# A change to a kernel

A Trainium2 kernel in raw Bass. Each change is traced through the code before it is run; then its result is given, and at the end why.

## The inputs

From the reference program:

~~~python
kernel_name = 'mk_adj_ffn_d1_adj_r2_18bb9a'
~~~

The reference program's inputs, by name, type and shape:

~~~text
x: float32 [2048, 128]
adj: float32 [2048, 2048]
L0_gnn_gcn_w: float32 [128, 128]
L0_gnn_gcn_b: float32 [128]
L0_gnn_ln_g: float32 [128]
L0_gnn_ln_b: float32 [128]
L0_gnn_w_in: float32 [128, 512]
L0_gnn_conv_w: float32 [256, 4]
L0_gnn_conv_b: float32 [256]
L0_gnn_w_xp: float32 [256, 40]
L0_gnn_w_dt: float32 [8, 256]
L0_gnn_b_dt: float32 [256]
L0_gnn_A_log: float32 [256, 16]
L0_gnn_D_skip: float32 [256]
L0_gnn_w_out: float32 [256, 128]
L0_ffn_router_w: float32 [8, 128]
L0_ffn_w1: float32 [8, 341, 128]
L0_ffn_w2: float32 [8, 128, 341]
L0_ffn_w3: float32 [8, 341, 128]
~~~

## The kernel

This version passes the check below. Parts that the changes do not touch are left out, as marked.

~~~python
from contextlib import ExitStack
import concourse.bass as bass
from concourse import mybir
F32 = mybir.dt.float32
BF16 = mybir.dt.bfloat16
U32 = mybir.dt.uint32
ALU = mybir.AluOpType
ACT = mybir.ActivationFunctionType
P = 128
L = 2048
D = 128
DI = 256
HALVES = DI // P
NS = 16
RANK = 8
TAPS = 4
E = 8
HID = 341
EPS = 1e-5
T = 512
CHUNKS = L // T
J = T // P
JT = L // P
PIECE = 4
PIECES = JT // PIECE
HT = [128, 128, HID - 256]
STEPS = E * len(HT)
BC0 = 32
PRE = TAPS - 1
OWN_ALONE = (2, 4, 6, 8, 10, 12, 13, 14, 15)
OWN_BESIDE = (13, 14, 15)
def first(k):
    return isinstance(k, int) and k == 0
def last(k):
    return isinstance(k, int) and k == CHUNKS - 1
def own_states(k):
    return OWN_ALONE if first(k) else OWN_BESIDE
def shared(n_own):
    return NS - n_own - 1
def adds_before(k):
    return 0 if first(k) else shared(len(OWN_ALONE)) + (k - 1) * shared(len(OWN_BESIDE))
def own_before(k):
    return 0 if first(k) else len(OWN_ALONE) + 1 + (k - 1) * (len(OWN_BESIDE) + 1)
SPARE_USERS = ("graph_g", "graph_turn", "x", "z", "xp", "dt", "gate_x")
AFTER = {"u": ("x", 1), "graph_rows": ("graph_g", 0)}
STATE_PIECES = {"decay": -4, "row_b": -4, "drive": -4, "row_c": 1, "scan": 5, "weigh": 10, "keep": 15, "add": 25}
BESIDE = {
    "skip": (15,), "z": (30, 40), "w_out": (0,), "norm": (6,), "x_turn": (10,), "route": (20,),
    "x": (60, 70), "u": (86,), "xp": (90,), "dt": (100, 106), "soft": (120, 126),
    "gated": tuple(21 + 12 * e for e in range(E)), "gate_x": tuple(26 + 13 * e for e in range(E)), "ffn_open": (31,),
    "step": tuple(35 + s * 4.7 for s in range(STEPS)), "ffn_close": (146,), "ffn_out": (151,),
}
ALONE = {
    "skip": (15,), "z": (30, 40),
    "x": (70, 80), "u": (96,), "xp": (100,), "dt": (110, 116), "soft": (130, 136),
}
STAGE_A = {
    1: {"graph_z": (0,), "graph_g": (3,), "graph_rows": (6,), "graph_norm": (16,), "graph_turn": (18,)},
    2: {"graph": (17, 27, 37, 47), "graph_z": (51,), "graph_g": (54,), "graph_rows": (56,), "graph_norm": (66,), "graph_turn": (68,)},
    3: {"graph": (67, 77, 87, 97), "graph_z": (101,), "graph_g": (104,), "graph_rows": (106,), "graph_norm": (116,), "graph_turn": (118,)},
}
SHIFT = {"pe": {}, "act": {}, "dve": {}, "pool": {}}
OF_FORMER = ("w_out", "norm", "x_turn", "route", "gated", "gate_x", "ffn_open", "step", "ffn_close", "ffn_out")
OF_THIS = ("skip", "z")
def opening():
    kinds = [("graph", 0, 0), ("graph", 1, 0), ("graph", 2, 0), ("graph", 3, 0), ("graph_z", 0, 0), ("graph_g", 0, 0),
             ("graph", 0, 1), ("graph", 1, 1), ("graph_rows", 0, 0), ("graph_norm", 0, 0), ("graph_turn", 0, 0),
             ("x", 0, 0), ("x", 1, 0), ("graph", 2, 1), ("u", 0, 0), ("xp", 0, 0), ("graph", 3, 1), ("dt", 0, 0), ("dt", 1, 0),
             ("soft", 0, 0), ("soft", 1, 0), ("turn_over", 0, 0), ("decay", 0, 0), ("row_b", 0, 0), ("drive", 0, 0)]
    return kinds
def closing(c):
    kinds = [("w_out", 0), ("norm", 0), ("x_turn", 0), ("route", 0), ("gated", 0), ("gated", 1), ("gate_x", 0), ("ffn_open", 0)]
    for s in range(STEPS):
        e = s // len(HT) + 1
        if s % len(HT) == 0 and e < E:
            if e + 1 < E:
                kinds.append(("gated", e + 1))
            kinds.append(("gate_x", e))
        kinds.append(("step", s))
    return [(what, i, c) for what, i in kinds + [("ffn_close", 0), ("ffn_out", 0)]]
def phase(engine, k, c, m):
    timed = []
    for what, at in STATE_PIECES.items():
        for i in range(NS):
            if 10 * i + at < 0:
                if m is not None:
                    timed.append((153, what, i, m))
            else:
                timed.append((10 * i + at, what, i, k))
    if m is not None:
        timed.append((151, "turn_over", 0, m))
    timed.append((170, "gate_y", 0, k))
    for what, times in (ALONE if c is None else BESIDE).items():
        chunk = c if what in OF_FORMER else k if what in OF_THIS else m
        if chunk is not None:
            timed += [(at, what, i, chunk) for i, at in enumerate(times)]
    if c is None:
        for chunk, table in STAGE_A.items():
            timed += [(at, what, i, chunk) for what, times in table.items() for i, at in enumerate(times)]
    timed = [(at + SHIFT[engine].get(what, 0), n, what, i, chunk) for n, (at, what, i, chunk) in enumerate(timed)]
    return [(what, i, chunk) for _, _, what, i, chunk in sorted(timed, key=lambda piece: piece[:2])]
def numbered(order, spare_order, before):
    held = {piece: n for n, piece in enumerate(piece for piece in spare_order if piece[0] in SPARE_USERS)}
    out = []
    for what, i, chunk in order:
        if what in SPARE_USERS:
            n = held[what, i, chunk]
        elif what == "step":
            n = held["gate_x", i // len(HT), chunk] + 1
        elif what in AFTER:
            n = held[AFTER[what] + (chunk,)] + 1
        else:
            n = 0
        out.append((what, i, chunk, before + n))
    return out
def spares(order):
    return sum(piece[0] in SPARE_USERS for piece in order)
def program(engine):
    head = {e: opening() + phase(e, 0, None, 1) for e in ("pe", engine)}
    body = {e: phase(e, "k", "c", "m") for e in ("pe", engine)}
    tail = {e: phase(e, CHUNKS - 1, CHUNKS - 2, None) + closing(CHUNKS - 1) for e in ("pe", engine)}
    per_head, per_body = spares(head["pe"]), spares(body["pe"])
    def loop(c):
        chunk = {"c": c, "k": c + 1, "m": c + 2}
        return [(what, i, chunk[role], held + per_body * c) for what, i, role, held in numbered(body[engine], body["pe"], per_head)]
    return (numbered(head[engine], head["pe"], 0), loop,
            numbered(tail[engine], tail["pe"], per_head + per_body * (CHUNKS - 2)))
def build_kernel(nc, A, out):
    with ExitStack() as ctx:
        def sb(name, shape, dt=F32):
            return ctx.enter_context(nc.sbuf_tensor(name, shape, dt))
        def sem(name):
            return ctx.enter_context(nc.semaphore(name))
        def bank(name):
            return ctx.enter_context(nc.psum_tensor(name, [P, T], F32))
# ... lines 136 to 140 left out
        gated = sb("gated", [P, 2, J, D])
# ... lines 142 to 144 left out
        out_sb = sb("out_sb", [P, T])
# ... lines 146 to 162 left out
        w_out = sb("w_out", [P, HALVES, D])
# ... lines 164 to 169 left out
        pick = sb("pick", [P, 2 * NS], BF16)
# ... lines 171 to 175 left out
        mv1 = sb("mv1", [P, JT, 2])
        ve1 = sb("ve1", [P, JT])
        rs1 = sb("rs1", [P, JT])
# ... lines 179 to 187 left out
        def x_t(k):
            return h_t[:, bass.ds(k * T, T)]
# ... lines 190 to 201 left out
        low = xh
        rest = xh[:, 0, :]
# ... lines 204 to 206 left out
        decay = sb("decay", [P, 2, HALVES, T])
        drive = sb("drive", [P, 2, HALVES, T])
# ... lines 209 to 216 left out
        mv2 = sb("mv2", [P, J, 2])
        ve2 = sb("ve2", [P, J])
        rs2 = sb("rs2", [P, J])
# ... lines 220 to 234 left out
        C_ROW = bank("C_ROW")
        B_ROW = bank("B_ROW")
        SPARE = bank("SPARE")
        H1 = [bank(f"H1_{i}") for i in range(2)]
        H3 = [bank(f"H3_{i}") for i in range(2)]
        OUT = bank("OUT")
# ... lines 241 to 246 left out
        out_dma = sem("out_dma")
# ... lines 248 to 258 left out
        dve_mvg = sem("dve_mvg")
        pool_r1 = sem("pool_r1")
        dve_xn1 = sem("dve_xn1")
        dve_ffn_w = sem("dve_ffn_w")
        dve_c = sem("dve_c")
        dve_halved = sem("dve_halved")
        pool_c2 = sem("pool_c2")
        act_c = sem("act_c")
        pool_c = sem("pool_c")
        pe_x = sem("pe_x")
        pe_z = sem("pe_z")
        spare_read = sem("spare_read")
        act_xth = sem("act_xth")
        act_zth = sem("act_zth")
        dve_u = sem("dve_u")
        pool_stack = sem("pool_stack")
        pool_sz = sem("pool_sz")
        pe_xp = sem("pe_xp")
        pe_dt = sem("pe_dt")
        act_pre = sem("act_pre")
        act_ew = sem("act_ew")
        act_low = sem("act_low")
        act_ln = sem("act_ln")
        dve_dt = sem("dve_dt")
        dve_dtu = sem("dve_dtu")
        pe_B = sem("pe_B")
# ... lines 285 to 288 left out
        dve_stack = sem("dve_stack")
# ... lines 290 to 298 left out
        pool_r2 = sem("pool_r2")
# ... lines 300 to 317 left out
        act_out = sem("act_out")
        def over(ap, shape):
            return ap.broadcast_to(shape)
# ... lines 321 to 344 left out
        def _(sp):
            def load_x(q):
                rows = slice(q * PIECE, (q + 1) * PIECE)
                sp.dma_start(xn[:, rows, :], A["x"][:, rows, :]).then_inc(ld_x[q], 16)
            def load_piece(i):
                k, q = divmod(i, PIECES)
                if i >= 2:
                    sp.wait_ge(pe_adj, i - 1)
                sp.dma_start(adj_sb[:, i % 2], A["adj"][k, :, q * PIECE:(q + 1) * PIECE, :]).then_inc(ld_adj[i % 2], 16)
            def load_res(k):
                if not first(k):
                    sp.wait_ge(dve_x2, k)
                sp.dma_start(x_res[:], A["x"][:, bass.ds(k * J, J), :]).then_inc(ld_res, 16)
            def store(k):
                sp.wait_ge(act_out, k + 1)
                sp.dma_start(out[:, bass.ds(k * T, T)], out_sb[:]).then_inc(out_dma, 16)
            load_x(0)
            load_x(1)
            load_piece(0)
            load_x(2)
            load_x(3)
            load_piece(1)
            for dst, src in small_loads:
                sp.dma_start(dst, src).then_inc(ld_cst, 16)
            load_piece(2)
            load_piece(3)
            for dst, src in w_loads:
                sp.dma_start(dst, src).then_inc(ld_w, 16)
            for i in range(PIECES, 2 * PIECES + 2):
                load_piece(i)
            load_res(0)
            for dst, src in ffn_loads:
                sp.dma_start(dst, src).then_inc(ld_ffn, 16)
            for i in range(2 * PIECES + 2, CHUNKS * PIECES):
                load_piece(i)
            with sp.Fori(0, CHUNKS - 2) as c:
                load_res(c + 1)
                store(c)
            load_res(CHUNKS - 1)
            store(CHUNKS - 2)
            store(CHUNKS - 1)
            sp.wait_ge(out_dma, 16 * CHUNKS)
        @block.tensor
        def _(pe):
            head, loop, tail = program("pe")
            def piece(what, i, k, held):
                if what in SPARE_USERS and not (isinstance(held, int) and held == 0):
                    pe.wait_ge(spare_read, held)
# ... lines 393 to 402 left out
                elif what == "graph_g":
                    if first(k):
                        pe.wait_ge(ld_cst, 16 * len(small_loads))
                    pe.wait_ge(act_z, k + 1)
                    for j in range(J):
# ... lines 408 to 414 left out
                elif what == "x":
                    if first(k) and i == 0:
                        pe.wait_ge(ld_w, 16 * len(w_loads))
                        pe.wait_ge(dve_prep, 1)
                    for tap in range(TAPS):
                        mm = pe.matmul(SPARE[:], w_tap[:, tap, i * P:(i + 1) * P], h_t[:, bass.ds(k * T + tap, T)],
                                       start=(tap == 0), stop=(tap == TAPS - 1))
                    mm.then_inc(pe_x, 1)
                elif what == "z":
                    pe.matmul(SPARE[:], w_in[:, DI + i * P:DI + (i + 1) * P], h_t[:, bass.ds(k * T + PRE, T)],
                              start=True, stop=True).then_inc(pe_z, 1)
                elif what == "xp":
                    pe.wait_ge(dve_u, k + 1)
                    for h in range(HALVES):
                        mm = pe.matmul(SPARE[:], w_xp[:, h, :], u[:, h, :], start=(h == 0), stop=(h == HALVES - 1))
                    mm.then_inc(pe_xp, 1)
                elif what == "dt":
                    pe.matmul(SPARE[:], w_dt[:, i * P:(i + 1) * P], xps[0:RANK, :], start=True, stop=True).then_inc(pe_dt, 1)
                elif what == "row_b":
                    if i == 0:
                        pe.wait_ge(dve_stack, k + 1)
                    if not first(k) or i >= 1:
                        pe.wait_ge(act_B, k * NS + i)
                    pe.matmul(B_ROW[:], over(pick[:, i:i + 1], [P, P]), stack[:], start=True, stop=True).then_inc(pe_B, 1)
                elif what == "row_c":
                    if not first(k) or i >= 1:
                        pe.wait_ge(dve_prod, k * NS + i)
                    pe.matmul(C_ROW[:], over(pick[:, NS + i:NS + i + 1], [P, P]), stack[:], start=True, stop=True).then_inc(pe_C, 1)
                elif what == "w_out":
                    pe.wait_ge(dve_yg, k + 1)
                    for j in range(J):
                        for h in range(HALVES):
# ... lines 447 to 459 left out
                elif what == "gate_x":
                    pe.wait_ge(pool_gated, k * E + i + 1)
                    for j in range(J):
                        mm = pe.transpose(SPARE[:, j * P:(j + 1) * P], gated[:, i % 2, j, :], ident[:])
                    mm.then_inc(pe_gt, 1)
                elif what == "ffn_open":
                    pe.wait_ge(act_z, CHUNKS)
                    pe.wait_ge(dve_x2, k + 1)
                    pe.wait_ge(act_xt, k + 1)
                    for j in range(J):
                        mm = pe.matmul(OUT[:, j * P:(j + 1) * P], x2[:, j, :], ident[:], start=(j == 0), stop=False,
                                       skip_group_check=True)
                    mm.then_inc(pe_x2, 1)
                    pe.wait_ge(dve_lg, k + 1)
                elif what == "step":
                    e, m = divmod(i, len(HT))
                    M = HT[m]
                    col = e * HID + m * P
                    if i >= 2:
                        pe.wait_ge(dve_a1, k * STEPS + i - 1)
                    pe.matmul(H1[i % 2][0:M, :], w1[:, col:col + M], x_t(k), start=True, stop=True).then_inc(pe_h1, 1)
                    if m == 0:
                        pe.wait_ge(spare_read, held)
                    if i >= 2:
                        pe.wait_ge(dve_hid, k * STEPS + i - 1)
                    pe.matmul(H3[i % 2][0:M, :], w3[:, col:col + M], gx[:, e % 4, :], start=True, stop=True).then_inc(pe_h3, 1)
                    if i >= 2:
# ... lines 487 to 490 left out
            def down(i, c):
                e, m = divmod(i, len(HT))
                pe.wait_ge(dve_hid, c * STEPS + i + 1)
                pe.matmul(OUT[:], w2[0:HT[m], m, e, :], hid[0:HT[m], i % 3, :], start=False, stop=(i == STEPS - 1),
                          skip_group_check=True).then_inc(pe_w2, 1)
            for p in head:
                piece(*p)
            pe.wait_ge(ld_ffn, 16 * len(ffn_loads))
            pe.wait_ge(dve_ffn_w, 1)
            with pe.Fori(0, CHUNKS - 2) as c:
# ... lines 501 to 505 left out
        def _(act):
            head, loop, tail = program("act")
            def piece(what, i, k, held):
# ... lines 509 to 520 left out
                    act.activation(h_t[:, bass.ds(PRE + k * T, T)], SPARE[:], ACT.Identity, scale=ln_g[:], bias=ln_b[:])\
                       .then_inc(spare_read, 1)
                elif what == "x":
                    if first(k):
                        act.wait_ge(dve_prep, 1)
                    act.wait_ge(pe_x, 2 * k + i + 1)
                    act.activation(xh[:, i, :], SPARE[:], ACT.Identity, bias=conv_bh[:, i:i + 1]).then_inc(spare_read, 1)
                elif what == "u":
                    act.wait_ge(spare_read, held)
                    act.activation(xth[:], xh[:], ACT.Tanh).then_inc(act_xth, 1)
                elif what == "z":
                    act.wait_ge(pe_z, 2 * k + i + 1)
                    act.copy(zh[:, i, :], SPARE[:]).then_inc(spare_read, 1)
                    if i == HALVES - 1:
                        act.wait_ge(spare_read, held + 1)
                        act.activation(zth[:], zh[:], ACT.Tanh).then_inc(act_zth, 1)
                elif what == "xp":
                    act.wait_ge(pe_xp, k + 1)
                    act.copy(xps[:], SPARE[:]).then_inc(spare_read, 1)
                elif what == "dt":
                    if i == 0 and not first(k):
                        act.wait_ge(pool_sz, k)
                    act.wait_ge(pe_dt, 2 * k + i + 1)
                    act.activation(pre[:, i, :], SPARE[:], ACT.Identity, bias=b_dt[:, i:i + 1]).then_inc(spare_read, 1)
                    if i == HALVES - 1:
# ... lines 546 to 549 left out
                        act.wait_ge(act_ew, k + 1)
                        act.wait_ge(pool_stack, k + 1)
                        act.activation(low[:], ew[:], ACT.Identity, bias=1.0).then_inc(act_low, 1)
                        act.wait_ge(act_low, k + 1)
                        act.activation(ln1p[:], low[:], ACT.Ln).then_inc(act_ln, 1)
                elif what == "decay":
                    if i == 0:
                        act.wait_ge(dve_dt, k + 1)
                    if not first(k) or i >= 2:
                        act.wait_ge(dve_scan, 2 * (k * NS + i - 1))
                    for h in range(HALVES):
                        act.activation(decay[:, i % 2, h, :], dt_[:, h, :], ACT.Exp, scale=a_neg[:, h, i:i + 1]).then_inc(act_decay, 1)
                elif what == "row_b":
                    act.wait_ge(pe_B, k * NS + i + 1)
                    if not first(k) or i >= 2:
                        act.wait_ge(pool_drive, k * NS + i - 1)
                    act.copy(b_row[:, i % 2, :], B_ROW[:]).then_inc(act_B, 1)
                elif what == "keep":
                    act.wait_ge(dve_scan, 2 * (k * NS + i + 1))
                    act.copy(state[:, i, :], hs[:, i % 2, :, T - 1]).then_inc(act_keep, 1)
                elif what == "skip":
                    if not first(k):
                        act.wait_ge(dve_yg, k)
                    for h in range(HALVES):
                        act.activation(yown[:, h, :], u[:, h, :], ACT.Identity, scale=d_skip[:, h:h + 1]).then_inc(act_skip, 1)
                elif what == "x_turn":
                    act.wait_ge(pe_xt, k + 1)
                    act.copy(x_now[:], H3[0][:]).then_inc(act_now, 1)
# ... lines 578 to 581 left out
                elif what == "gate_x":
                    act.wait_ge(pe_gt, k * E + i + 1)
                    if i >= 4:
                        act.wait_ge(pe_h3, k * STEPS + len(HT) * (i - 3))
                    act.copy(gx[:, i % 4, :], SPARE[:]).then_inc(spare_read, 1)
                elif what == "step":
                    M = HT[i % len(HT)]
                    act.wait_ge(pe_h1, k * STEPS + i + 1)
                    if i >= 4:
                        act.wait_ge(dve_hid, k * STEPS + i - 3)
                    act.activation(th[0:M, i % 4, :], H1[i % 2][0:M, :], ACT.Tanh).then_inc(act_th, 1)
                elif what == "ffn_out":
                    act.wait_ge(pe_w2, (k + 1) * STEPS)
                    act.copy(out_sb[:], OUT[:]).then_inc(act_out, 1)
            act.wait_ge(ld_cst, 16 * len(small_loads))
            act.activation(a_exp[:], a_log[:], ACT.Exp).then_inc(act_a, 1)
            for p in head:
                piece(*p)
            with act.Fori(0, CHUNKS - 2) as c:
                for p in loop(c):
                    piece(*p)
                act.wait_ge(out_dma, 16 * (c + 1))
            for p in tail:
                if p[0] == "w_out" and p[2] == CHUNKS - 1:
                    act.wait_ge(out_dma, 16 * (CHUNKS - 1))
                piece(*p)
        @block.vector
        def _(dve):
            head, loop, tail = program("dve")
            def row_stats(rows, stats, mv, own_stats, k, done):
                for j in range(J):
                    bn = dve.bn_stats(stats[:, j, :], rows[:, j, :])
                bn.then_inc(own_stats, 1)
                for j in range(J):
                    dve.wait_ge(ld_x[0], 16)
                    dve.wait_ge(own_stats, k + 1)
                    bn = dve.bn_aggr(mv[:, j, :], stats[:, j, :])
                bn.then_inc(done, 1)
            def norm_rows(dst, rows, mv, rs, tiles, done):
                for j in range(tiles):
                    last = dve.tensor_scalar(dst[:, j, :], rows[:, j, :], mv[:, j, 0:1], rs[:, j:j + 1], ALU.subtract, ALU.mult)
                last.then_inc(done, 1)
            def piece(what, i, k, held):
                if what == "graph_rows":
                    dve.wait_ge(spare_read, held)
                    dve.tensor_tensor(g_pre[:], g_pre[:],
                                      over(gcn_b[:].unsqueeze(1), [P, J, D]), ALU.add).then_inc(dve_g, 1)
                    dve.wait_ge(dve_g, k + 1)
                    dve.tensor_scalar(g_act[:], g_pre[:], 0.0, None, ALU.max).then_inc(own_relu, 1)
                    dve.wait_ge(own_relu, k + 1)
                    row_stats(g_act, statsg, mvg, own_gs, k, dve_mvg)
# ... lines 633 to 635 left out
                elif what == "u":
                    dve.wait_ge(act_xth, k + 1)
                    if not first(k):
                        dve.wait_ge(act_skip, 2 * k)
                    dve.scalar_tensor_tensor(u[:], xth[:], 1.0, xh[:], ALU.add, ALU.mult).then_inc(dve_u, 1)
                elif what == "soft":
                    if i == 0:
# ... lines 643 to 648 left out
                elif what == "turn_over":
                    dve.wait_ge(own_s, 2 * k + 2)
                    if not first(k):
                        dve.wait_ge(act_decay, 2 * k * NS)
                    dve.scalar_tensor_tensor(dt_[:], pre[:], 0.0, low[:], ALU.max, ALU.add).then_inc(dve_dt, 1)
                    if not first(k):
                        dve.wait_ge(pe_C, k * NS)
                    dve.tensor_copy(stack[:], stack_next[:]).then_inc(dve_stack, 1)
                    dve.wait_ge(dve_dt, k + 1)
                    if not first(k):
                        dve.wait_ge(pool_drive, k * NS)
# ... lines 660 to 694 left out
                elif what == "step":
                    M = HT[i % len(HT)]
# ... lines 697 to 703 left out
            def hidden(i, k):
                M = HT[i % len(HT)]
                dve.wait_ge(dve_a1, k * STEPS + i + 1)
                dve.wait_ge(pe_h3, k * STEPS + i + 1)
                if i >= 3:
                    dve.wait_ge(pe_w2, k * STEPS + i - 2)
                dve.tensor_tensor(hid[0:M, i % 3, :], th[0:M, i % 4, :], H3[i % 2][0:M, :], ALU.mult).then_inc(dve_hid, 1)
# ... lines 711 to 732 left out
            def own_add(i, k):
                own = own_states(k)
                nth = own.index(i)
                dve.wait_ge(dve_prod, k * NS + i + 1)
                if nth == 0:
                    dve.wait_ge(act_skip, 2 * (k + 1))
                else:
                    dve.wait_ge(own_y, own_before(k) + nth + (i == NS - 1))
                dve.tensor_tensor(yown[:], yown[:], ptmp[:], ALU.add).then_inc(own_y, 1)
            def route(k):
                n = [0]
                def own(ins):
                    n[0] += 1
                    ins.then_inc(own_r, 1)
                    dve.wait_ge(own_r, ROUTE * k + n[0])
# ... lines 748 to 775 left out
            ROUTE = 20
# ... lines 777 to 804 left out
            dve.wait_ge(ld_ffn, 16 * len(ffn_loads))
            dve.tensor_scalar(w1[:], w1[:], 0.5, None, ALU.mult).then_inc(dve_ffn_w, 1)
            with dve.Fori(0, CHUNKS - 2) as c:
                for p in loop(c):
# ... lines 809 to 812 left out
        def _(pool):
            head, loop, tail = program("pool")
            def rstd(mv, ve, rs, n, own, at, done):
                pool.tensor_tensor(ve[:, :], mv[:, :, 1], eps_row[:, 0:n], ALU.add).then_inc(own, 1)
                pool.wait_ge(own, at + 1)
                pool.tensor_tensor(rs[:, :], ve[:, :], minus_half[:, 0:n], ALU.pow).then_inc(done, 1)
            def piece(what, i, k, held):
                if what == "graph_rows":
                    pool.wait_ge(dve_mvg, k + 1)
                    rstd(mvg, veg, rsg, J, own_g, k, pool_rg)
                elif what == "z":
                    if i < HALVES - 1:
                        return
                    pool.wait_ge(act_zth, k + 1)
                    if not first(k):
                        pool.wait_ge(dve_yg, k)
                    pool.tensor_tensor(zth[:], zth[:], over(one[:].unsqueeze(2), [P, HALVES, T]), ALU.add).then_inc(own_z, 1)
                    pool.wait_ge(own_z, k + 1)
                    pool.tensor_tensor(sz[:], zth[:], zh[:], ALU.mult).then_inc(pool_sz, 1)
                elif what == "xp":
                    pool.wait_ge(spare_read, held + 1)
                    if not first(k):
                        pool.wait_ge(dve_stack, k)
                    at = 4 * k
                    pool.tensor_tensor(stack_next[:], xps[:], over(one[:, 0:1], [P, T]), ALU.mult).then_inc(own_b, 1)
                    pool.wait_ge(own_b, at + 1)
                    pool.tensor_tensor(rest[64:128, :], xps[64:128, :], stack_next[64:128, :], ALU.subtract).then_inc(own_b, 1)
                    pool.wait_ge(own_b, at + 2)
                    pool.tensor_tensor(stack_next[64:128, :], rest[64:128, :], over(one[64:128, 0:1], [64, T]), ALU.mult).then_inc(own_b, 1)
                    pool.wait_ge(own_b, at + 3)
                    pool.tensor_tensor(rest[96:128, :], rest[96:128, :], stack_next[96:128, :], ALU.subtract).then_inc(own_b, 1)
                    pool.wait_ge(own_b, at + 4)
                    pool.tensor_tensor(stack_next[96:128, :], rest[96:128, :], over(one[96:128, 0:1], [32, T]), ALU.mult)\
                        .then_inc(pool_stack, 1)
                    pool.wait_ge(pool_stack, k + 1)
                elif what == "drive":
                    if i == 0:
                        pool.wait_ge(dve_dtu, k + 1)
                    pool.wait_ge(act_B, k * NS + i + 1)
                    if not first(k) or i >= 2:
                        pool.wait_ge(dve_scan, 2 * (k * NS + i - 1))
                    pool.tensor_tensor(drive[:, i % 2], dtu[:], over(b_row[:, i % 2, :].unsqueeze(1), [P, HALVES, T]), ALU.mult)\
                        .then_inc(pool_drive, 1)
                elif what == "add":
                    add(i, k)
                elif what == "norm":
                    pool.wait_ge(dve_mv2, k + 1)
                    rstd(mv2, ve2, rs2, J, pool_c2, k, pool_r2)
                elif what == "gated":
                    if i == 0:
                        pool.wait_ge(dve_gate, k + 1)
                    if i >= 2:
                        pool.wait_ge(pe_gt, k * E + i - 1)
                    pool.tensor_tensor(gated[:, i % 2], xn2[:], over(gate[:, :, i:i + 1], [P, J, D]), ALU.mult)\
                        .then_inc(pool_gated, 1)
            def add(i, k):
                ours = [n for n in range(NS) if n not in own_states(k)]
                if i not in ours[1:]:
                    return
                nth = ours.index(i)
                pool.wait_ge(dve_prod, k * NS + i + 1)
                if nth >= 2:
                    pool.wait_ge(pool_y, adds_before(k) + nth - 1)
                pool.tensor_tensor(yacc[:], yacc[:], prod[:, nth % 2], ALU.add).then_inc(pool_y, 1)
            own_z, own_b, own_g = sem("own_z"), sem("own_b"), sem("own_g")
            pool.memset(minus_half[:], -0.5).then_inc(pool_set, 1)
            pool.memset(w_xp[:, :, RANK:BC0], 0.0).then_inc(pool_set, 1)
            pool.memset(h_t[:, 0:PRE], 0.0).then_inc(pool_set, 1)
            pool.memset(eps_row[:], EPS).then_inc(pool_set, 1)
            pool.memset(one[:], 1.0).then_inc(pool_set, 1)
            pool.wait_ge(pool_set, 5)
            for q in range(PIECES):
                pool.wait_ge(dve_mv1, q + 1)
                rows = slice(q * PIECE, (q + 1) * PIECE)
                rstd(mv1[:, rows], ve1[:, rows], rs1[:, rows], PIECE, pool_c, q, pool_r1)
            pool.wait_ge(ld_cst, 16 * len(small_loads))
            pool.tensor_copy(pick[:], pick_f[:]).then_inc(pool_set, 1)
            for p in head:
                piece(*p)
            with pool.Fori(0, CHUNKS - 2) as c:
                for p in loop(c):
# ... lines 894 to 896 left out
def kernel(x, adj, L0_gnn_gcn_w, L0_gnn_gcn_b, L0_gnn_ln_g, L0_gnn_ln_b, L0_gnn_w_in, L0_gnn_conv_w,
# ... lines 898 to 902 left out
    def tiles(a):
        a = np.asarray(a)
        return a.reshape(-1, P, a.shape[1]).transpose(1, 0, 2)
    def channels(v):
        return np.asarray(v).reshape(HALVES, P).T
    pick = np.zeros((P, 2 * NS), np.float32)
# ... lines 909 to 928 left out
    for name, a in arrays.items():
        a = np.ascontiguousarray(a)
        sent[f"in_{name}"] = a
        args[name] = nc.dram_tensor(f"in_{name}", a.shape, mybir.dt.from_np(a.dtype), kind="ExternalInput").ap()
    out = nc.dram_tensor("out_t", (D, L), F32, kind="ExternalOutput").ap()
# ... lines 934 to 937 left out
~~~

## The check

Each version is built for the chip and then run in the instruction-level simulator with its race detector on. The run must end, and the outputs must be finite and agree with the reference within bounds. A version can fail by a data race, a semaphore race, a deadlock, NaN or inf, wrong values, a read of memory that it has not written, or a refusal by the build. The simulator fills memory that was never written with NaN and refuses most reads of bytes that still belong to an earlier tile.

## Change 1, to the kernel above

~~~diff
--- before.py
+++ after.py
@@ -43,62 +43,104 @@
     return 0 if first(k) else len(OWN_ALONE) + 1 + (k - 1) * (len(OWN_BESIDE) + 1)
 SPARE_USERS = ("graph_g", "graph_turn", "x", "z", "xp", "dt", "gate_x")
 AFTER = {"u": ("x", 1), "graph_rows": ("graph_g", 0)}
-STATE_PIECES = {"decay": -4, "row_b": -4, "drive": -4, "row_c": 1, "scan": 5, "weigh": 10, "keep": 15, "add": 25}
-BESIDE = {
-    "skip": (15,), "z": (30, 40), "w_out": (0,), "norm": (6,), "x_turn": (10,), "route": (20,),
-    "x": (60, 70), "u": (86,), "xp": (90,), "dt": (100, 106), "soft": (120, 126),
-    "gated": tuple(21 + 12 * e for e in range(E)), "gate_x": tuple(26 + 13 * e for e in range(E)), "ffn_open": (31,),
-    "step": tuple(35 + s * 4.7 for s in range(STEPS)), "ffn_close": (146,), "ffn_out": (151,),
+ORDER = {
+    "first": {
+        "pe": """
+            graph:0-3@0 graph_g:0@0 graph:0-1@1 graph_turn:0@0 x:0 graph:2@1 x:1 graph:3@1 xp:0 graph:0@2 dt:0
+            graph:1@2 dt:1 graph_g:0@1 z:0 row_b:0 row_c:0 graph:2@2 row_b:1 graph_turn:0@1 row_c:1 graph:3@2
+            row_b:2 z:1 row_b:3 graph:0@3 row_c:2 row_b:4 graph_g:0@2 graph:1@3 row_c:3 row_b:5 x:0> row_c:4
+            row_b:6 graph:2@3 row_c:5 row_b:7 x:1> row_b:8 graph:3@3 row_c:6 graph_turn:0@2 row_b:9 xp:0>
+            row_c:7 row_b:10 graph_g:0@3 row_b:11 dt:0> row_c:8 row_b:12 dt:1> row_c:9-11 row_b:13
+            graph_turn:0@3 row_b:14 row_c:12 row_b:15 row_c:13-15 row_b:0>""",
+        "act": """
+            graph_z:0@0 graph_g:0@0 graph_turn:0@0 x:0-1 u:0 skip:0 graph_z:0@1 xp:0 dt:0-1 graph_g:0@1 decay:0
+            row_b:0 decay:1 z:0 keep:0 decay:2 row_b:1 graph_turn:0@1 graph_z:0@2 row_b:2 keep:1 decay:3
+            row_b:3 z:1 keep:2 decay:4 row_b:4 graph_g:0@2 keep:3 decay:5 row_b:5 x:0> keep:4 decay:6 row_b:6-7
+            keep:5 decay:7 x:1> u:0> row_b:8 keep:6 decay:8 graph_z:0@3 graph_turn:0@2 row_b:9 keep:7 decay:9
+            xp:0> row_b:10 graph_g:0@3 row_b:11 dt:0> keep:8 decay:10 dt:1> keep:9 decay:11 keep:10 decay:12
+            row_b:12 keep:11 decay:13 row_b:13 graph_turn:0@3 row_b:14 keep:12 decay:14 row_b:15 keep:13
+            decay:15 keep:14 decay:0> row_b:0> keep:15""",
+        "dve": """
+            graph_rows:0@0 graph_norm:0@0 u:0 soft:0 graph_rows:0@1 soft:1 graph_norm:0@1 turn_over:0 scan:0
+            weigh:0 scan:1 weigh:1 scan:2 weigh:2 scan:3 graph_rows:0@2 weigh:3 scan:4 weigh:4 scan:5 weigh:5
+            scan:6 graph_norm:0@2 u:0> weigh:6 scan:7 weigh:7 scan:8 graph_rows:0@3 weigh:8 scan:9 weigh:9
+            scan:10 weigh:10 soft:0> scan:11 graph_norm:0@3 weigh:11 scan:12 soft:1> weigh:12 scan:13 weigh:13
+            scan:14 weigh:14 turn_over:0> scan:15 weigh:15 gate_y:0""",
+        "pool": """
+            graph_rows:0@0 xp:0 graph_rows:0@1 drive:0-3 add:1 drive:4 z:1 drive:5 add:3 drive:6 graph_rows:0@2
+            drive:7 add:5 drive:8-9 xp:0> add:7 drive:10-11 graph_rows:0@3 add:9 drive:12-13 add:11 drive:14-15
+            drive:0>""",
+    },
+    "loop": {
+        "pe": """
+            z:0 row_b:1 row_c:0 row_b:2 z:1 w_out:0< row_b:3 x:0> row_b:4 row_c:1 x_turn:0< x:1> route:0<
+            row_c:2 ffn_open:0< row_b:5-6 row_c:3 gate_x:0< step:0< gate_x:1< step:1< row_c:4 gate_x:2< row_b:7
+            xp:0> step:2< row_c:5 row_b:8 dt:0> step:3< row_c:6 gate_x:3< step:4< row_c:7 row_b:9 dt:1> step:5<
+            row_b:10 row_c:8 step:6< row_b:11 row_c:9 step:7< row_b:12 step:8< gate_x:4< step:9< row_c:10
+            gate_x:5< step:10< gate_x:6< row_c:11 step:11< gate_x:7< row_c:12 row_b:13 step:12-13< row_c:13
+            row_b:14 step:14< row_c:14 row_b:15 step:15< row_c:15 step:16< row_b:0> step:17-23< ffn_close:0<""",
+        "act": """
+            decay:1 row_b:1 z:0 row_b:2 skip:0 z:1 keep:0 decay:2 row_b:3 x:0> row_b:4 x_turn:0< keep:1 decay:3
+            keep:2 decay:4 route:0< x:1> row_b:5 u:0> keep:3 gate_x:0< decay:5 row_b:6 step:0< keep:4 decay:6
+            gate_x:1< step:1< gate_x:2< row_b:7 xp:0> keep:5 step:2< decay:7 row_b:8 dt:0> step:3< keep:6
+            decay:8 gate_x:3< step:4< row_b:9 keep:7 decay:9 step:5< row_b:10 keep:8 decay:10 step:6< row_b:11
+            keep:9 decay:11 step:7-8< dt:1> step:9< gate_x:4< keep:10 decay:12 gate_x:5< row_b:12 step:10<
+            keep:11 decay:13 gate_x:6< step:11< gate_x:7< row_b:13 keep:12 decay:14 step:12-13< keep:13
+            decay:15 row_b:14 step:14< row_b:15 step:15< keep:14 decay:0> step:16< row_b:0> keep:15 step:17-23<
+            ffn_out:0<""",
+        "dve": """
+            scan:0 norm:0< weigh:0 x_turn:0< scan:1 weigh:1 scan:2 route:0< weigh:2 scan:3 u:0> weigh:3 scan:4
+            step:0-1< weigh:4 scan:5 step:2< weigh:5 scan:6 step:3< weigh:6 step:4< scan:7 weigh:7 step:5<
+            scan:8 weigh:8 step:6< scan:9 step:7-8< weigh:9 scan:10 soft:0> step:9< weigh:10 scan:11 soft:1>
+            step:10< weigh:11 scan:12 step:11< weigh:12 step:12< scan:13 step:13< weigh:13 step:14< scan:14
+            weigh:14 step:15< turn_over:0> scan:15 step:16< weigh:15 gate_y:0 step:17-23< ffn_close:0<""",
+        "pool": """
+            drive:1-2 norm:0< z:1 drive:3 add:1 gated:0-1< drive:4 add:2 gated:2< drive:5 add:3 drive:6
+            gated:3< add:4 drive:7 gated:4< add:5 drive:8 gated:5< add:6 drive:9 xp:0> add:7 gated:6< drive:10
+            add:8 drive:11 gated:7< add:9 drive:12 add:10-11 drive:13 add:12 drive:14-15 drive:0>""",
+    },
+    "last": {
+        "pe": """
+            w_out:0< row_c:0 row_b:1 z:0 row_b:2 row_c:1 x_turn:0< row_b:3 z:1 route:0< ffn_open:0< row_c:2
+            row_b:4-6 row_c:3-4 gate_x:0< step:0< gate_x:1< step:1< row_c:5 gate_x:2< row_b:7 step:2< row_c:6
+            row_b:8 step:3< gate_x:3< row_b:9 step:4< row_c:7 step:5< gate_x:4< row_b:10 step:6< row_c:8
+            row_b:11 step:7< gate_x:5< step:8< row_c:9 row_b:12 gate_x:6< step:9-10< row_c:10 gate_x:7<
+            step:11< row_c:11 row_b:13 step:12< row_c:12 row_b:14 step:13< row_c:13 row_b:15 step:14< row_c:14
+            step:15< row_c:15 step:16-23< ffn_close:0< w_out:0 x_turn:0 route:0 ffn_open:0 gate_x:0-1 step:0-1
+            gate_x:2-3 step:2-3 gate_x:4 step:4 gate_x:5 step:5 gate_x:6 step:6-8 gate_x:7 step:9-23
+            ffn_close:0""",
+        "act": """
+            decay:1 keep:0 skip:0 row_b:1 decay:2 row_b:2 z:0 x_turn:0< row_b:3 keep:1 decay:3 z:1 route:0<
+            row_b:4-5 keep:2 decay:4 keep:3 decay:5 gate_x:0< row_b:6 step:0< keep:4 decay:6 gate_x:1< step:1<
+            gate_x:2< row_b:7 keep:5 step:2< decay:7 row_b:8 step:3< keep:6 decay:8 gate_x:3< step:4< row_b:9
+            step:5< keep:7 decay:9 gate_x:4< step:6< row_b:10 step:7< keep:8 decay:10 gate_x:5< step:8<
+            row_b:11 keep:9 decay:11 gate_x:6< step:9< row_b:12 keep:10 step:10< decay:12 step:11< gate_x:7<
+            keep:11 decay:13 row_b:13 step:12< keep:12 decay:14 row_b:14 step:13< row_b:15 step:14< keep:13
+            decay:15 keep:14 step:15-16< keep:15 step:17-23< ffn_out:0< x_turn:0 route:0 gate_x:0-1 step:0-1
+            gate_x:2-3 step:2-3 gate_x:4 step:4-5 gate_x:5 step:6-8 gate_x:6 step:9-11 gate_x:7 step:12-23
+            ffn_out:0""",
+        "dve": """
+            scan:0 norm:0< weigh:0 x_turn:0< scan:1 weigh:1 route:0< scan:2 weigh:2 scan:3 weigh:3 scan:4
+            step:0< weigh:4 step:1< scan:5 weigh:5 step:2< scan:6 step:3< weigh:6 step:4< scan:7 step:5<
+            weigh:7 step:6< scan:8 step:7< weigh:8 scan:9 step:8< weigh:9 step:9< scan:10 step:10< weigh:10
+            scan:11 step:11< weigh:11 scan:12 step:12< weigh:12 step:13< scan:13 weigh:13 step:14< scan:14
+            weigh:14 step:15< scan:15 step:16< weigh:15 gate_y:0 step:17-23< ffn_close:0< norm:0 x_turn:0
+            route:0 step:0-23 ffn_close:0""",
+        "pool": """
+            norm:0< drive:1-3 add:1 z:1 gated:0-1< drive:4 add:2 gated:2< drive:5 add:3 drive:6 gated:3< add:4
+            drive:7 gated:4< add:5 drive:8 gated:5< add:6 drive:9 gated:6< add:7 drive:10 add:8 gated:7<
+            drive:11 add:9 drive:12 add:10 drive:13 add:11 drive:14 add:12 drive:15 norm:0 gated:0-7""",
+    },
 }
-ALONE = {
-    "skip": (15,), "z": (30, 40),
-    "x": (70, 80), "u": (96,), "xp": (100,), "dt": (110, 116), "soft": (130, 136),
-}
-STAGE_A = {
-    1: {"graph_z": (0,), "graph_g": (3,), "graph_rows": (6,), "graph_norm": (16,), "graph_turn": (18,)},
-    2: {"graph": (17, 27, 37, 47), "graph_z": (51,), "graph_g": (54,), "graph_rows": (56,), "graph_norm": (66,), "graph_turn": (68,)},
-    3: {"graph": (67, 77, 87, 97), "graph_z": (101,), "graph_g": (104,), "graph_rows": (106,), "graph_norm": (116,), "graph_turn": (118,)},
-}
-SHIFT = {"pe": {}, "act": {}, "dve": {}, "pool": {}}
-OF_FORMER = ("w_out", "norm", "x_turn", "route", "gated", "gate_x", "ffn_open", "step", "ffn_close", "ffn_out")
-OF_THIS = ("skip", "z")
-def opening():
-    kinds = [("graph", 0, 0), ("graph", 1, 0), ("graph", 2, 0), ("graph", 3, 0), ("graph_z", 0, 0), ("graph_g", 0, 0),
-             ("graph", 0, 1), ("graph", 1, 1), ("graph_rows", 0, 0), ("graph_norm", 0, 0), ("graph_turn", 0, 0),
-             ("x", 0, 0), ("x", 1, 0), ("graph", 2, 1), ("u", 0, 0), ("xp", 0, 0), ("graph", 3, 1), ("dt", 0, 0), ("dt", 1, 0),
-             ("soft", 0, 0), ("soft", 1, 0), ("turn_over", 0, 0), ("decay", 0, 0), ("row_b", 0, 0), ("drive", 0, 0)]
-    return kinds
-def closing(c):
-    kinds = [("w_out", 0), ("norm", 0), ("x_turn", 0), ("route", 0), ("gated", 0), ("gated", 1), ("gate_x", 0), ("ffn_open", 0)]
-    for s in range(STEPS):
-        e = s // len(HT) + 1
-        if s % len(HT) == 0 and e < E:
-            if e + 1 < E:
-                kinds.append(("gated", e + 1))
-            kinds.append(("gate_x", e))
-        kinds.append(("step", s))
-    return [(what, i, c) for what, i in kinds + [("ffn_close", 0), ("ffn_out", 0)]]
-def phase(engine, k, c, m):
-    timed = []
-    for what, at in STATE_PIECES.items():
-        for i in range(NS):
-            if 10 * i + at < 0:
-                if m is not None:
-                    timed.append((153, what, i, m))
-            else:
-                timed.append((10 * i + at, what, i, k))
-    if m is not None:
-        timed.append((151, "turn_over", 0, m))
-    timed.append((170, "gate_y", 0, k))
-    for what, times in (ALONE if c is None else BESIDE).items():
-        chunk = c if what in OF_FORMER else k if what in OF_THIS else m
-        if chunk is not None:
-            timed += [(at, what, i, chunk) for i, at in enumerate(times)]
-    if c is None:
-        for chunk, table in STAGE_A.items():
-            timed += [(at, what, i, chunk) for what, times in table.items() for i, at in enumerate(times)]
-    timed = [(at + SHIFT[engine].get(what, 0), n, what, i, chunk) for n, (at, what, i, chunk) in enumerate(timed)]
-    return [(what, i, chunk) for _, _, what, i, chunk in sorted(timed, key=lambda piece: piece[:2])]
+def pieces(name, engine, former, own, following):
+    out = []
+    for token in ORDER[name][engine].split():
+        what, rest = token.split(":")
+        rest, _, fixed = rest.partition("@")
+        chunk = int(fixed) if fixed else former if rest.endswith("<") else following if rest.endswith(">") else own
+        low, _, high = rest.strip("<>").partition("-")
+        out += [(what, i, chunk) for i in range(int(low), int(high or low) + 1)]
+    return out
 def numbered(order, spare_order, before):
     held = {piece: n for n, piece in enumerate(piece for piece in spare_order if piece[0] in SPARE_USERS)}
     out = []
@@ -116,12 +158,12 @@
 def spares(order):
     return sum(piece[0] in SPARE_USERS for piece in order)
 def program(engine):
-    head = {e: opening() + phase(e, 0, None, 1) for e in ("pe", engine)}
-    body = {e: phase(e, "k", "c", "m") for e in ("pe", engine)}
-    tail = {e: phase(e, CHUNKS - 1, CHUNKS - 2, None) + closing(CHUNKS - 1) for e in ("pe", engine)}
+    head = {e: pieces("first", e, None, 0, 1) for e in ("pe", engine)}
+    body = {e: pieces("loop", e, "former", "own", "following") for e in ("pe", engine)}
+    tail = {e: pieces("last", e, CHUNKS - 2, CHUNKS - 1, None) for e in ("pe", engine)}
     per_head, per_body = spares(head["pe"]), spares(body["pe"])
     def loop(c):
-        chunk = {"c": c, "k": c + 1, "m": c + 2}
+        chunk = {"former": c, "own": c + 1, "following": c + 2}
         return [(what, i, chunk[role], held + per_body * c) for what, i, role, held in numbered(body[engine], body["pe"], per_head)]
     return (numbered(head[engine], head["pe"], 0), loop,
             numbered(tail[engine], tail["pe"], per_head + per_body * (CHUNKS - 2)))
@@ -262,9 +304,9 @@
         dve_ffn_w = sem("dve_ffn_w")
         dve_c = sem("dve_c")
         dve_halved = sem("dve_halved")
-        pool_c2 = sem("pool_c2")
+        pool_own2 = sem("pool_own2")
         act_c = sem("act_c")
-        pool_c = sem("pool_c")
+        pool_own1 = sem("pool_own1")
         pe_x = sem("pe_x")
         pe_z = sem("pe_z")
         spare_read = sem("spare_read")
@@ -275,7 +317,6 @@
         pool_sz = sem("pool_sz")
         pe_xp = sem("pe_xp")
         pe_dt = sem("pe_dt")
-        act_pre = sem("act_pre")
         act_ew = sem("act_ew")
         act_low = sem("act_low")
         act_ln = sem("act_ln")
@@ -383,7 +424,7 @@
             load_res(CHUNKS - 1)
             store(CHUNKS - 2)
             store(CHUNKS - 1)
-            sp.wait_ge(out_dma, 16 * CHUNKS)
+            sp.wait_ge(out_dma, 16 * (CHUNKS + 1))
         @block.tensor
         def _(pe):
             head, loop, tail = program("pe")
@@ -421,6 +462,7 @@
                                        start=(tap == 0), stop=(tap == TAPS - 1))
                     mm.then_inc(pe_x, 1)
                 elif what == "z":
+                    pe.wait_ge(dve_u, k + 1)
                     pe.matmul(SPARE[:], w_in[:, DI + i * P:DI + (i + 1) * P], h_t[:, bass.ds(k * T + PRE, T)],
                               start=True, stop=True).then_inc(pe_z, 1)
                 elif what == "xp":
@@ -437,6 +479,8 @@
                         pe.wait_ge(act_B, k * NS + i)
                     pe.matmul(B_ROW[:], over(pick[:, i:i + 1], [P, P]), stack[:], start=True, stop=True).then_inc(pe_B, 1)
                 elif what == "row_c":
+                    if i == 0:
+                        pe.wait_ge(dve_stack, k + 1)
                     if not first(k) or i >= 1:
                         pe.wait_ge(dve_prod, k * NS + i)
                     pe.matmul(C_ROW[:], over(pick[:, NS + i:NS + i + 1], [P, P]), stack[:], start=True, stop=True).then_inc(pe_C, 1)
@@ -463,6 +507,8 @@
                         mm = pe.transpose(SPARE[:, j * P:(j + 1) * P], gated[:, i % 2, j, :], ident[:])
                     mm.then_inc(pe_gt, 1)
                 elif what == "ffn_open":
+                    if last(k):
+                        pe.wait_ge(act_out, k)
                     pe.wait_ge(act_z, CHUNKS)
                     pe.wait_ge(dve_x2, k + 1)
                     pe.wait_ge(act_xt, k + 1)
@@ -524,18 +570,24 @@
                     if first(k):
                         act.wait_ge(dve_prep, 1)
                     act.wait_ge(pe_x, 2 * k + i + 1)
+                    if i == 0 and not first(k):
+                        act.wait_ge(dve_dt, k)
                     act.activation(xh[:, i, :], SPARE[:], ACT.Identity, bias=conv_bh[:, i:i + 1]).then_inc(spare_read, 1)
                 elif what == "u":
                     act.wait_ge(spare_read, held)
                     act.activation(xth[:], xh[:], ACT.Tanh).then_inc(act_xth, 1)
                 elif what == "z":
                     act.wait_ge(pe_z, 2 * k + i + 1)
+                    if i == 0:
+                        act.wait_ge(dve_dt, k + 1)
                     act.copy(zh[:, i, :], SPARE[:]).then_inc(spare_read, 1)
                     if i == HALVES - 1:
                         act.wait_ge(spare_read, held + 1)
                         act.activation(zth[:], zh[:], ACT.Tanh).then_inc(act_zth, 1)
                 elif what == "xp":
                     act.wait_ge(pe_xp, k + 1)
+                    if not first(k):
+                        act.wait_ge(pool_stack, k)
                     act.copy(xps[:], SPARE[:]).then_inc(spare_read, 1)
                 elif what == "dt":
                     if i == 0 and not first(k):
@@ -568,6 +620,7 @@
                     act.wait_ge(dve_scan, 2 * (k * NS + i + 1))
                     act.copy(state[:, i, :], hs[:, i % 2, :, T - 1]).then_inc(act_keep, 1)
                 elif what == "skip":
+                    act.wait_ge(dve_u, k + 1)
                     if not first(k):
                         act.wait_ge(dve_yg, k)
                     for h in range(HALVES):
@@ -592,6 +645,7 @@
                     act.activation(th[0:M, i % 4, :], H1[i % 2][0:M, :], ACT.Tanh).then_inc(act_th, 1)
                 elif what == "ffn_out":
                     act.wait_ge(pe_w2, (k + 1) * STEPS)
+                    act.wait_ge(out_dma, 16 * (k + 1))
                     act.copy(out_sb[:], OUT[:]).then_inc(act_out, 1)
             act.wait_ge(ld_cst, 16 * len(small_loads))
             act.activation(a_exp[:], a_log[:], ACT.Exp).then_inc(act_a, 1)
@@ -600,10 +654,7 @@
             with act.Fori(0, CHUNKS - 2) as c:
                 for p in loop(c):
                     piece(*p)
-                act.wait_ge(out_dma, 16 * (c + 1))
             for p in tail:
-                if p[0] == "w_out" and p[2] == CHUNKS - 1:
-                    act.wait_ge(out_dma, 16 * (CHUNKS - 1))
                 piece(*p)
         @block.vector
         def _(dve):
@@ -857,7 +908,7 @@
                     add(i, k)
                 elif what == "norm":
                     pool.wait_ge(dve_mv2, k + 1)
-                    rstd(mv2, ve2, rs2, J, pool_c2, k, pool_r2)
+                    rstd(mv2, ve2, rs2, J, pool_own2, k, pool_r2)
                 elif what == "gated":
                     if i == 0:
                         pool.wait_ge(dve_gate, k + 1)
@@ -875,6 +926,7 @@
                     pool.wait_ge(pool_y, adds_before(k) + nth - 1)
                 pool.tensor_tensor(yacc[:], yacc[:], prod[:, nth % 2], ALU.add).then_inc(pool_y, 1)
             own_z, own_b, own_g = sem("own_z"), sem("own_b"), sem("own_g")
+            pool.memset(out_sb[:, 0:1], 0.0).then_inc(out_dma, 16)
             pool.memset(minus_half[:], -0.5).then_inc(pool_set, 1)
             pool.memset(w_xp[:, :, RANK:BC0], 0.0).then_inc(pool_set, 1)
             pool.memset(h_t[:, 0:PRE], 0.0).then_inc(pool_set, 1)
@@ -884,7 +936,7 @@
             for q in range(PIECES):
                 pool.wait_ge(dve_mv1, q + 1)
                 rows = slice(q * PIECE, (q + 1) * PIECE)
-                rstd(mv1[:, rows], ve1[:, rows], rs1[:, rows], PIECE, pool_c, q, pool_r1)
+                rstd(mv1[:, rows], ve1[:, rows], rs1[:, rows], PIECE, pool_own1, q, pool_r1)
             pool.wait_ge(ld_cst, 16 * len(small_loads))
             pool.tensor_copy(pick[:], pick_f[:]).then_inc(pool_set, 1)
             for p in head:
~~~

### Trace

1. The diff, in order.
 - Timing tables, `phase`, `opening` and `closing` are replaced by `ORDER` strings and `pieces`. This touches the piece order on all four engines and the `held` numbers.
 - `program` uses the roles former, own and following, mapped to c, c+1 and c+2.
 - `pool_c`/`pool_c2` are renamed `pool_own1`/`pool_own2`, and `act_pre` is dropped.
 - SP's last wait becomes `16 * (CHUNKS + 1)`.
 - PE: `z` waits `dve_u`, `row_c` 0 waits `dve_stack`, and the last `ffn_open` waits `act_out`.
 - Act: `x` and `z` wait `dve_dt`, `xp` waits `pool_stack`, `skip` waits `dve_u`, and `ffn_out` waits `out_dma`. The two old `out_dma` waits go.
 - Pool: a memset of `out_sb[:, 0:1]` increments `out_dma` by 16.

2. Parser. `x:0>` gives chunk following, and `graph:0-3@0` gives chunk 0, i 0..3. `route:0<` has rest `0<`, so former. `gated:0-1<` keeps `<` at the end, is stripped and then split, giving 0 and 1. The strings are read correctly.

3. Completeness. Head row_b, decay and drive run 0..15 plus `0>`; loop and last start at 1. Scan, weigh, keep and row_c run 0..15. Chunk 0 `add` needs the non-own states after 0: 1, 3, 5, 7, 9, 11, exactly the list; `shared(9)` = 6. Later chunks need 1..12, also listed. Nothing is missing or doubled.

4. Does Act drain SPARE in the order PE fills it? Head PE: g0, turn0, x0, x1, xp, dt0, dt1, g1, z0, turn1, z1, g2, x0>, x1>, turn2, xp>, g3, dt0>, dt1>, turn3. Act has the same twenty. Loop PE: z0, z1, x0>, x1>, gate 0,1,2, xp>, dt0>, gate3, dt1>, gate 4..7, fifteen; Act is the same. Last: z0, z1, gates 0..7 twice, the same. The held values 0..19, then 20+15c, agree.

5. Head deadlock, first trips. Act `decay:0` needs `dve_dt` 1. Turn_over follows rows@1, which needs g@1, and that precedes `decay:0` on Act. PE `z:0` needs only g@1 drained. Pool `drive:4` before `z:1` needs Act `row_b:4`, which follows Act `z:1` and does not wait for Pool's z. Act `dt:0>` needs `pool_sz` 1, supplied by then. Progress holds.

6. Head, end. DVE `turn_over:0>` stands before `scan:15`. It waits `act_decay` 32 (decay 15 precedes `decay:0>` on Act), `pe_C` 16 (row_c 15 needs prod 15, from weigh 14, earlier on DVE) and `pool_drive` 16 (drive 15 needs scans 0..13). No cycle. Act `decay:0>` needs `dve_scan` 30, scans 0..14, met before scan 15.

7. Loop, middle. PE issues `dt:1>` before step 5 while Act drains it after step 8. The next SPARE user is `gate_x:4`, after PE step 8, and PE steps 5..8 need only gates 1 and 2. Pool `gated:6` before `drive:10` needs `pe_gt` 5, from PE `gate_x:4`, which waits for Act `dt:1>`. The rest of that piece, after its drain of SPARE, needs `pool_stack` from Pool `xp:0>`, earlier than `gated:6`. Keep 10 comes after `gate_x:4` on Act, so the chain runs forward.

8. Loop and tail, gx slots. Act `gate_x:7` waits `pe_h3` 12, steps 0..11. PE step 11 belongs to e=3 and needs only gate 3 drained, so PE reaches it in the loop, tail and closing orders. Closing `gate_x:5` waits 6, steps 0..5, and PE issues step 5 before `gate_x:6`. In the tail PE `row_b:4-6` needs Act rows 4 and 5. Act runs them after `route`, with drives 0..3 behind `drive:1-3` and the preceding `drive:0>`. This closes too.

9. Buffer reuse: `low = xh`. Act `x` for chunk k writes xh after `dve_dt` k, the turn_over that read low. Low itself waited `pool_stack`, so Pool's use of `rest` is over. The new `xp` wait keeps xps until Pool is done. `skip` reads u after `dve_u` k+1, and the next u waits `act_skip` 2k. `z` waits `dve_dt` k+1, and `dt` waits `pool_sz`; whatever pre shares with zh is covered both ways.

10. `x_t(c)` occupies columns cT..cT+T. `x(c+1)` starts at (c+1)T. `z(c)` was drained by Act before Act's `x_turn(c)` writes. No overlap remains unordered.

11. Could PE `graph:0@2`, now before `graph_g:0@1`, overwrite a bank that Act graph_z@1 has not read? The graph branch and its bank lie in lines left out, so the printed lines do not decide it.

12. OUT. Act's `x_turn`/`route` follows the former `ffn_out`, and `ffn_open` waits `act_xt` k+1; for the last chunk `act_out` 3 is explicit as well. The w_out bank is in left-out lines.

13. `out_dma`. Pool's memset gives 16. Act `ffn_out` 0 waits 16; store(0) needs `act_out` 1, so only the memset can meet it. Chunks 1, 2, 3 wait 32, 48, 64, each needing the previous store whole. SP ends on 80 = 16 + 4·16. At most one store is outstanding, so no partial counts mix. The memset's write to out_sb column 0 is ordered before Act's copy by that same wait.

14. Is an engine increment on a DMA semaphore legal? The Trainium skill's DMA page says to dedicate a semaphore and have it 0 at first DMA use; here it is 16 at store(0). Its overview also gives compute increments as 1. The arithmetic is sound, but this departs from that guidance, and a refusal cannot be excluded. The skill does not say what the build does with it.

15. Names. `pool_own1`/`pool_own2` are used at both printed sites. `act_pre` has no printed use. The memset to SBUF from Pool is legal, and no memory grows.

16. Weighing: orders match, no cycle appears in head, loop or last, and reused buffers have waits. The riskiest new access is the memset of `out_sb` with its 16 on `out_dma`, closed by `act.wait_ge(out_dma, 16 * (k + 1))`. What remains is refusal of the mixed semaphore, or the unseen graph bank wait. The forecast is a pass.

Verdict before the run: it passes the check (chance of passing: 70 in 100).

### Result

The version passed the check.

## Why change 1 passed

A near version read memory that it had not written, or went out of bounds:

~~~text
RuntimeError: Attempt to read data for sbuf tensor pick (id: 39) accessed memory that's uninitialized
~~~

From that version to this one (the hunks that bear on the fault; 10 others are left out):

~~~diff
--- before.py
+++ after.py
@@ -45,27 +47,27 @@
     "first": {
         "pe": """
-            row_c:0 z:0 graph:0-1@0 z:1 graph:2-3@0 graph_g:0@0 graph:0-1@1 graph_turn:0@0 x:0 graph:2@1 x:1
-            graph:3@1 xp:0 graph:0@2 dt:0 graph:1@2 dt:1 graph_g:0@1 graph_turn:0@1 row_b:0 x:0> row_b:1
-            graph:2@2 row_c:1 row_b:2 graph:3@2 row_c:2 row_b:3 x:1> row_c:3 row_b:4 graph:0@3 row_b:5
-            graph_g:0@2 row_c:4 row_b:6 graph:1@3 row_c:5 row_b:7 xp:0> row_b:8 graph:2@3 graph_turn:0@2
-            row_c:6 row_b:9 graph:3@3 row_c:7 dt:0> graph_g:0@3 row_b:10 dt:1> row_c:8 row_b:11 row_c:9-10
-            graph_turn:0@3 row_b:12 row_c:11 row_b:13-15 row_c:12-15 row_b:0>""",
+            graph:0-3@0 graph_g:0@0 graph:0-1@1 graph_turn:0@0 x:0 graph:2@1 x:1 graph:3@1 xp:0 graph:0@2 dt:0
+            graph:1@2 dt:1 graph_g:0@1 z:0 row_b:0 row_c:0 graph:2@2 row_b:1 graph_turn:0@1 row_c:1 graph:3@2
+            row_b:2 z:1 row_b:3 graph:0@3 row_c:2 row_b:4 graph_g:0@2 graph:1@3 row_c:3 row_b:5 x:0> row_c:4
+            row_b:6 graph:2@3 row_c:5 row_b:7 x:1> row_b:8 graph:3@3 row_c:6 graph_turn:0@2 row_b:9 xp:0>
+            row_c:7 row_b:10 graph_g:0@3 row_b:11 dt:0> row_c:8 row_b:12 dt:1> row_c:9-11 row_b:13
+            graph_turn:0@3 row_b:14 row_c:12 row_b:15 row_c:13-15 row_b:0>""",
         "act": """
-            skip:0 z:0-1 graph_z:0@0 graph_g:0@0 graph_turn:0@0 x:0-1 u:0 graph_z:0@1 xp:0 dt:0-1 graph_g:0@1
-            graph_turn:0@1 decay:0 row_b:0 decay:1 x:0> row_b:1 keep:0 decay:2 row_b:2 keep:1 decay:3
-            graph_z:0@2 row_b:3 keep:2 decay:4 x:1> row_b:4 u:0> keep:3 decay:5 row_b:5 graph_g:0@2 row_b:6
-            keep:4 decay:6 row_b:7 xp:0> row_b:8 keep:5 decay:7 graph_turn:0@2 keep:6 decay:8 graph_z:0@3 dt:0>
-            row_b:9 keep:7 decay:9 graph_g:0@3 row_b:10 dt:1> keep:8 decay:10 keep:9 decay:11 row_b:11
-            graph_turn:0@3 keep:10 decay:12 row_b:12-13 keep:11 decay:13 row_b:14-15 keep:12 decay:14 keep:13
+            graph_z:0@0 graph_g:0@0 graph_turn:0@0 x:0-1 u:0 skip:0 graph_z:0@1 xp:0 dt:0-1 graph_g:0@1 decay:0
+            row_b:0 decay:1 z:0 keep:0 decay:2 row_b:1 graph_turn:0@1 graph_z:0@2 row_b:2 keep:1 decay:3
+            row_b:3 z:1 keep:2 decay:4 row_b:4 graph_g:0@2 keep:3 decay:5 row_b:5 x:0> keep:4 decay:6 row_b:6-7
+            keep:5 decay:7 x:1> u:0> row_b:8 keep:6 decay:8 graph_z:0@3 graph_turn:0@2 row_b:9 keep:7 decay:9
+            xp:0> row_b:10 graph_g:0@3 row_b:11 dt:0> keep:8 decay:10 dt:1> keep:9 decay:11 keep:10 decay:12
+            row_b:12 keep:11 decay:13 row_b:13 graph_turn:0@3 row_b:14 keep:12 decay:14 row_b:15 keep:13
             decay:15 keep:14 decay:0> row_b:0> keep:15""",
         "dve": """
             graph_rows:0@0 graph_norm:0@0 u:0 soft:0 graph_rows:0@1 soft:1 graph_norm:0@1 turn_over:0 scan:0
-            weigh:0 scan:1 weigh:1 scan:2 weigh:2 scan:3 weigh:3 scan:4 u:0> weigh:4 graph_rows:0@2 scan:5
-            graph_norm:0@2 weigh:5 scan:6 weigh:6 scan:7 weigh:7 graph_rows:0@3 scan:8 weigh:8 scan:9 weigh:9
-            graph_norm:0@3 soft:0> scan:10 soft:1> weigh:10 scan:11 weigh:11 scan:12 weigh:12 scan:13 weigh:13
+            weigh:0 scan:1 weigh:1 scan:2 weigh:2 scan:3 graph_rows:0@2 weigh:3 scan:4 weigh:4 scan:5 weigh:5
+            scan:6 graph_norm:0@2 u:0> weigh:6 scan:7 weigh:7 scan:8 graph_rows:0@3 weigh:8 scan:9 weigh:9
+            scan:10 weigh:10 soft:0> scan:11 graph_norm:0@3 weigh:11 scan:12 soft:1> weigh:12 scan:13 weigh:13
             scan:14 weigh:14 turn_over:0> scan:15 weigh:15 gate_y:0""",
         "pool": """
-            z:1 graph_rows:0@0 xp:0 graph_rows:0@1 drive:0-2 add:1 drive:3-4 add:3 drive:5-6 graph_rows:0@2
-            xp:0> drive:7 add:5 drive:8-9 add:7 drive:10 graph_rows:0@3 add:9 drive:11-13 add:11 drive:14-15
+            graph_rows:0@0 xp:0 graph_rows:0@1 drive:0-3 add:1 drive:4 z:1 drive:5 add:3 drive:6 graph_rows:0@2
+            drive:7 add:5 drive:8-9 xp:0> add:7 drive:10-11 graph_rows:0@3 add:9 drive:12-13 add:11 drive:14-15
             drive:0>""",
     },
@@ -477,4 +480,6 @@
                     pe.matmul(B_ROW[:], over(pick[:, i:i + 1], [P, P]), stack[:], start=True, stop=True).then_inc(pe_B, 1)
                 elif what == "row_c":
+                    if i == 0:
+                        pe.wait_ge(dve_stack, k + 1)
                     if not first(k) or i >= 1:
                         pe.wait_ge(dve_prod, k * NS + i)
~~~

The easiest place to break was the first selector matmul, which reads `pick[:, NS + i:NS + i + 1]` and `stack[:]`. The near version put `row_c:0` first on PE. For k = 0, i = 0 its printed branch had no wait at all, because the `dve_prod` wait is skipped. It could run before Pool's `pool.tensor_copy(pick[:], pick_f[:])`, and the message names `pick` as uninitialized.

Here `row_c:0` follows `row_b:0`, and both carry `pe.wait_ge(dve_stack, k + 1)`. The value 1 comes from `turn_over:0`, which takes `low`. Act makes `low` and `ln1p` only after `act.wait_ge(pool_stack, k + 1)`. Pool gives that increment in `xp:0`, which it reaches after copying `pick`. The middle link through `soft` is partly left out, so that part is likely. In the kernel before the change, the opening put `row_b` 0 ahead of every `row_c`, and its wait gave the same cover.

The rule for a plain matmul's operands is the message's: no read before the first write.

The `out_dma` offset also holds: one memset plus four stores make 80, and each `ffn_out` waits for the earlier ones.

The trace in hindsight. The forecast was right, but no step tested who writes `pick` before `row_c:0`; step 16 named `out_sb` as the riskiest access instead. Step 13's count is sound.

Step 5 is false in "PE `z:0` needs only g@1 drained": it also has `pe.wait_ge(dve_u, k + 1)`, value 1, already met by `u:0`. Step 8 is false in "needs only gate 3 drained": in the loop PE reaches step 11 after `gate_x:6<`, which needs gate 5 drained, and step 11 also waits on `dve_a1` and `dve_hid`. Step 7 has the same slip in "PE steps 5..8 need only gates 1 and 2": those steps also wait on `dve_a1` and `dve_hid`, and they are queued behind `dt:1>`, which needs gate 3 drained. None of these slips changes the outcome.

Steps 10, 11 and 12 rest partly on left-out lines. The pass settles step 14's doubt about the build and step 11's for the simulator; the chip was not run.

To carry over. When a hand-written order moves pieces of an engine's queue, check the first piece that reads each set-up tensor for a wait that implies its writer, especially where `first(k)` skips the usual wait.
